# A change to a kernel

A Trainium2 kernel in raw Bass. Each change is traced through the code before it is run; then its result is given, and at the end why.

## The kernel

This version passes the check below. Parts that the changes do not touch are left out, as marked.

~~~python
import math
import concourse.bass as bass
from concourse import mybir
from contextlib import ExitStack
P = 128
FP32 = mybir.dt.float32
I32 = mybir.dt.int32
U32 = mybir.dt.uint32
BF16 = mybir.dt.bfloat16
ALU = mybir.AluOpType
ACT = mybir.ActivationFunctionType
BN_EPS = 1e-5
LN_EPS = 1e-5
def wait(eng, sem, value):
    if value > 0:
        eng.wait_ge(sem, value)
class Chain:
    def __init__(self, eng, sem):
        self.eng, self.sem, self.count = eng, sem, 0
    def mark(self, instruction):
        instruction.then_inc(self.sem, 1)
        self.count += 1
    def join(self):
        self.eng.wait_ge(self.sem, self.count)
    def link(self, instruction):
        self.mark(instruction)
        self.join()
def gnn_kernel(nc, x, src, dst, edge_attr, edge_type, weight, root, bias, gamma, beta, out):
    N, D = x.shape
    E = src.shape[0]
    L, R = weight.shape[0], weight.shape[1]
    assert D == P and edge_attr.shape == (E, D) and L == 2
    CW = 8
    F = -(-N // (P * CW)) * CW
    FE = F
    NC = F // CW
    PV = N - (P - 1) * F
    assert E == N and 0 < PV < F and PV % CW == 0
    FULL = PV // CW
    ROWS = P * (F + 2)
    PADDST = P * (F + 1)
    KEYS = (R + 1) * ROWS
    BIG = float(1 << 22)
    T = P - 1
    H = 4
    W4 = H * D
    NT = -(-E // T)
    NTP = -(-NT // P) * P
    NB = NTP // P
    NG = -(-NT // H)
    FULLB = NT // P
    assert NB == FULLB + 1 and T * (P * FULLB) + T < E
    REST = NT - FULLB * P
    ENDW = E - (T * (NT - 1) - 1)
    HB, XB, SM, OB = 14, 4, 3, 4
    SLOTS = 4
    ZW = 14 * D
    ZN = F * D // ZW
    CZ = -(-((KEYS + P) // P) // ZW)
    KEPT = 34
    ARENA = KEPT * CW * D
    def tiles(g):
        return range(g * H, min(g * H + H, NT))
    ctx = ExitStack()
    with ctx:
        def sb(name, shape, dt=FP32):
            return ctx.enter_context(nc.sbuf_tensor(name, shape, dt))
        def sem(name):
            return ctx.enter_context(nc.semaphore(name))
        def dram(name, shape):
            return nc.dram_tensor(name, shape, FP32, kind="Internal").ap()
        h1_tab = dram("h1_rows", [P * F, D])
        acc = [dram(f"acc_{l}", [P * F, D]) for l in range(L)]
        inv_tab = dram("inv_rows", [P * F + 1, 1])
        key_count = dram("key_count", [KEYS + P, 1])
        spill = dram("spill", [P, (NC - KEPT) * CW * D])
        arena = sb("arena", [P, ARENA])
        chunk_mem = sb("chunk_mem", [P, 2 * SLOTS * CW * D])
        used = {"arena": 0, "chunk": 0}
        def part(which, mem, shape, dt=FP32):
            n = math.prod(shape[1:])
            flat = mem[:, used[which]:used[which] + n]
            used[which] += n
            if dt != FP32:
                flat = flat.bitcast(dt)
            if len(shape) == 3:
                flat = flat.rearrange("p (a b) -> p a b", a=shape[1])
            if len(shape) == 4:
                flat = flat.rearrange("p (a b c) -> p a b c", a=shape[1], b=shape[2])
            return flat
        def early(shape, dt=FP32):
            return part("arena", arena, shape, dt)
        def setup(shape, dt=FP32):
            return part("chunk", chunk_mem, shape, dt)
        ident = sb("ident", [P, P])
        ones = sb("ones", [P, P])
        pidx = sb("pidx", [P, 1])
        pidx_i = sb("pidx_i", [P, 1], I32)
        w_sb = [early([P, R * D]) for l in range(L)]
        root_sb = sb("root_sb", [P, L * D])
        vec = sb("vec", [P, 6])
        bn_col = sb("bn_col", [P, L, 2])
        bn_b = sb("bn_b", [P, 2, D])
        flag_i = sb("flag_i", [1, 1], I32)
        falls = sb("falls", [P, 1])
        zeros = early([P, ZW])
        type_i = setup([P, FE], I32)
        dst_i = setup([P, FE], I32)
        type_f = setup([P, FE])
        dst_x = setup([P, FE + 2])
        dst_f = dst_x[:, 1:FE + 1]
        as_prev = setup([P, FE])
        as_next = setup([P, FE])
        run = setup([P, FE])
        key = setup([P, FE])
        key_i = setup([P, FE], U32)
        add_i = setup([P, FE], U32)
        in_tile = setup([P, FE])
        total = setup([P, FE])
        inv = setup([P, FE])
        eq = setup([P, FE])
        tmp = setup([P, FE])
        zcol = setup([P, FE])
        rank_w = setup([P, P])
        places = setup([P, P])
        places_i = setup([P, P], I32)
        same_key = setup([P, D])
        junk = setup([P, D])
        near_i = sb("near_i", [P, 2], I32)
        tails = sb("tails", [P, 2, R])
        through = sb("through", [P, 2])
        carry_in = sb("carry_in", [P, 2, R])
        row_in = setup([P, 4, P])[0:R]
        row_carry = setup([P, 2, P + 1])[0:R]
        mk_mem = early([P, 2 * R * W4])
        used["mk"] = 0
        def before_mk(shape, dt=FP32):
            return part("mk", mk_mem, shape, dt)
        tm_src = before_mk([P, NB, P + 1], I32)
        tm_dst = before_mk([P, NB, P + 1], I32)
        tm_type = before_mk([P, NB, P + 1], I32)
        tm_inv = before_mk([P, NB, P])
        srcf = before_mk([P, NB, P])
        dstf = before_mk([P, NB, P + 1])
        rank = before_mk([P, NB, P])
        step = before_mk([P, NB, P])
        inside = before_mk([P, NB, P])
        keep = before_mk([P, NB, P])
        kill = before_mk([P, NB, P])
        cont = sb("cont", [P, NB])
        src_t = early([P, NTP], U32)
        idx_t = early([P, NTP], U32)
        dst_t = early([P, NTP])
        ikey_t = early([P, NTP])
        inv_t = early([P, NTP])
        hb = early([P, HB, H, D])
        xb = early([P, XB, H, D])
        mt = early([P, 2, W4])
        rows_b = early([P, NB * P])[:, :].bitcast(BF16).rearrange("p (k b e) -> p k b e", k=2, b=NB)
        ident_b = early([P, P // 2])[:, :].bitcast(BF16)
        mk = mk_mem.rearrange("p (s r n) -> p s r n", s=2, r=R)
        sm = early([P, SM, W4])
        yb = early([P, 2, H, D])
        ob = early([P, OB, H, D])
        st6 = sb("st6", [P, CW, 6])
        mv = sb("mv", [P, CW, 2])
# ... lines 167 to 183 left out
        def pb(name):
            return ctx.enter_context(nc.psum_tensor(name, [P, W4], FP32))
        ps_t = [pb("ps_t0"), pb("ps_t1")]
        ps_y = [pb("ps_y0"), pb("ps_y1")]
        ps_o = [pb("ps_o0"), pb("ps_o1")]
        ps_s = [pb("ps_s0"), pb("ps_s1")]
# ... lines 190 to 192 left out
        dve_slow = sem("dve_slow")
        consts = sem("consts")
        blank = sem("blank")
        tm_in = sem("tm_in")
        idx_in = sem("idx_in")
        params_in = sem("params_in")
        counts_zero = sem("counts_zero")
        acc_zero = [sem("acc_zero0"), sem("acc_zero1")]
        flag_ps = sem("flag_ps")
        falls_ready = sem("falls_ready")
# ... lines 203 to 228 left out
        scat_out = [sem(f"scat_out{s}") for s in range(OB)]
# ... lines 230 to 270 left out
        def row_dma(eng, tile, a, c, semaphore, load):
            n = P if c < FULL else P - 1
            far = bass.AP(a.tensor, c * CW * D, [[F * D, n], [1, CW * D]]).rearrange("p (c d) -> p c d", d=D)
            for lo, hi in ((0, 112), (112, n)):
                o, i = (tile[lo:hi], far[lo:hi]) if load else (far[lo:hi], tile[lo:hi])
                eng.dma_start(o, i).then_inc(semaphore, 16)
        def table_dma(eng, tile, a, c, semaphore, load):
            far = bass.AP(a.tensor, c * CW * D, [[F * D, P], [1, CW * D]])
            near = tile.rearrange("p c d -> p (c d)")
            o, i = (near, far) if load else (far, near)
            eng.dma_start(o, i).then_inc(semaphore, 16)
        def slot_uses(gg, ring):
            return gg // ring + 1
        def tiles_done(gg, ring):
            return sum(len(tiles(k % NG)) for k in range(gg % ring, gg + 1, ring))
        def chunk_uses(c):
            return c // SLOTS + 1
        def xb_parts(g):
            ts = tiles(g)
            a, w = ts[0], len(ts)
            if g == 0:
                return [(1, 113, 0, 1, 0), (113, P, 0, 1, 112), (0, P, 1, w - 1, T - 1)]
            if ts[-1] == NT - 1:
                return [(0, P, a, w - 1, T * a - 1), (0, ENDW, NT - 1, 1, T * (NT - 1) - 1)]
            return [(0, P, a, w, T * a - 1)]
        def xb_count(gg):
            return 16 * sum(len(xb_parts(k % NG)) for k in range(gg % XB, gg + 1, XB))
        @block.sync
        def _(sp):
            sp.wait_ge(blank, 1)
            for near, far in ((tm_src, src), (tm_dst, dst), (tm_type, edge_type)):
                sp.dma_start(near[0:1, 0, 1:P + 1], bass.AP(far.tensor, 0, [[P, 1], [1, P]])).then_inc(tm_in, 16)
                for a, b in ((1, 113), (113, P)):
                    sp.dma_start(near[a:b, 0, :], bass.AP(far.tensor, T * a - 1, [[T, b - a], [1, P + 1]])).then_inc(tm_in, 16)
                sp.dma_start(near[:, 1:FULLB, :],
                             bass.AP(far.tensor, T * P - 1, [[T, P], [T * P, FULLB - 1], [1, P + 1]])).then_inc(tm_in, 16)
                sp.dma_start(near[0:REST - 1, FULLB, :],
                             bass.AP(far.tensor, T * P * FULLB - 1, [[T, REST - 1], [1, P + 1]])).then_inc(tm_in, 16)
                sp.dma_start(near[REST - 1:REST, FULLB, 0:ENDW],
                             bass.AP(far.tensor, T * (NT - 1) - 1, [[P, 1], [1, ENDW]])).then_inc(tm_in, 16)
            for near, far in ((type_i, edge_type), (dst_i, dst)):
                for a, b in ((0, 112), (112, P - 1)):
                    sp.dma_start(near[a:b, :], bass.AP(far.tensor, a * FE, [[FE, b - a], [1, FE]])).then_inc(idx_in, 16)
                sp.dma_start(near[P - 1:P, 0:PV], bass.AP(far.tensor, (P - 1) * FE, [[FE, 1], [1, PV]])).then_inc(idx_in, 16)
            with nc.allow_non_contiguous_dma(reason="single columns, once"):
                sp.dma_start(near_i[1:P, 0:1], bass.AP(dst.tensor, FE - 1, [[FE, P - 1], [1, 1]])).then_inc(idx_in, 16)
                sp.dma_start(near_i[0:P - 1, 1:2], bass.AP(dst.tensor, FE, [[FE, P - 1], [1, 1]])).then_inc(idx_in, 16)
            def edge_rows(g, l):
                gg = l * NG + g
                wait(sp, t_ready, gg - XB + 1)
                for lo, hi, t, w, e in xb_parts(g):
                    j = t - g * H
                    far = bass.AP(edge_attr.tensor, e * D, [[D, hi - lo], [T * D, w], [1, D]])
                    sp.dma_start(xb[lo:hi, gg % XB, j:j + w, :], far).then_inc(xb_in[gg % XB], 16)
# ... lines 325 to 327 left out
            sp.wait_ge(inv_ready, 1)
            sp.dma_start(bass.AP(inv_tab.tensor, 1, [[F, P], [1, F]]), inv[:, :]).then_inc(inv_out, 16)
            sp.wait_ge(inv_out, 32)
            sp.dma_start(tm_inv[:, 0:FULLB, :], bass.AP(inv_tab.tensor, 0, [[T, P], [T * P, FULLB], [1, P]])).then_inc(tminv_in, 16)
            sp.dma_start(tm_inv[0:REST, FULLB, :], bass.AP(inv_tab.tensor, T * P * FULLB, [[T, REST], [1, P]])).then_inc(tminv_in, 16)
            for l in range(L):
                for n in range(NG):
                    if l > 0 or n >= 2:
                        edge_rows(n, l)
                    if l == 0 and n % 3 == 0 and n // 3 < ZN:
                        far = bass.AP(acc[1].tensor, (n // 3) * ZW, [[F * D, P], [1, ZW]])
                        sp.dma_start(far, zeros[:, :]).then_inc(acc_zero[1], 16)
                for s in range(OB):
                    last = max(k for k in range((l + 1) * NG) if k % OB == s)
                    sp.wait_ge(scat_out[s], 16 * tiles_done(last, OB))
                if l == 0:
                    for c in range(NC):
# ... lines 345 to 348 left out
                        wait(sp, h1_out[s], 16 * (c // SLOTS))
                        table_dma(sp, ac[:, s, :, :], acc[0], c, ac_in[s], True)
                else:
                    for s in range(SLOTS):
                        last = max(k for k in range(NC) if k % SLOTS == s)
                        sp.wait_ge(h1_out[s], 16 * chunk_uses(last))
                    for c in range(NC):
# ... lines 356 to 358 left out
                        wait(sp, sT_ps, NC + c - SLOTS + 1)
                        table_dma(sp, ac[:, s, :, :], acc[1], c, ac_in[s], True)
            sp.wait_ge(hT_ps, 2 * NC)
            for c in range(NC):
# ... lines 363 to 365 left out
                if c >= KEPT:
                    k = c - KEPT
                    if k < 2:
                        sp.wait_ge(spill_out[0], 16 * ((NC - KEPT + 1) // 2))
                        sp.wait_ge(spill_out[1], 16 * ((NC - KEPT) // 2))
                    else:
                        sp.wait_ge(fT_ps, 2 * (c - 1))
                    sp.dma_start(spare[:, k % 2, :], spill[:, k * CW * D:(k + 1) * CW * D]).then_inc(spill_in[k % 2], 16)
            for s in range(SLOTS):
                last = max(k for k in range(NC) if k % SLOTS == s)
                sp.wait_ge(f_out[s], 32 * chunk_uses(last))
        @block.gpsimd
        def _(pool):
            own = Chain(pool, pool_own)
            gp = nc.gpsimd
            own.link(gp.memset(ident[:, :], 0.0))
            gp.affine_select(out=ident[:, :], in_=ident[:, :], compare_op=ALU.not_equal, fill=1.0, base=0,
                             pattern=[[-1, P]], channel_multiplier=1).then_inc(consts, 1)
            own.link(gp.memset(rank_w[:, :], float(2 * P + 1)))
            gp.affine_select(out=rank_w[:, :], in_=rank_w[:, :], compare_op=ALU.is_gt, fill=1.0, base=0,
                             pattern=[[-1, P]], channel_multiplier=1).then_inc(consts, 1)
            gp.iota(places_i[:, :], pattern=[[-1, P]], base=P, channel_multiplier=0).then_inc(consts, 1)
            gp.iota(pidx_i[:, :], pattern=[[0, 1]], base=0, channel_multiplier=1).then_inc(consts, 1)
            def at(ap):
                return bass.IndirectOffsetOnAxis(ap=ap, axis=0)
            def gather(g, t, l):
                gg = l * NG + g
                if t == g * H:
                    wait(pool, tr_ps, gg - HB + 1)
                pool.indirect_dma_start(out=hb[:, gg % HB, t - g * H, :], out_offset=None, in_=(x, h1_tab)[l],
                                        in_offset=at(src_t[:, t:t + 1])).then_inc(got[gg % HB], 16)
            def scatter(g, t, l, add):
                gg = l * NG + g
                if t == g * H:
                    pool.wait_ge(ob_ready, gg + 1)
                how = {"compute_op": ALU.add} if add else {}
                pool.indirect_dma_start(out=acc[l], out_offset=at(idx_t[:, t:t + 1]), in_=ob[:, gg % OB, t - g * H, :],
                                        in_offset=None, bounds_check=N - 1, oob_is_err=False, **how).then_inc(scat_out[gg % OB], 16)
            def scatter_alone(g, t, l):
                gg = l * NG + g
                j = t - g * H
                if j > 0:
                    pool.wait_ge(scat_out[gg % OB], 16 * (tiles_done(gg, OB) - len(tiles(g)) + j))
                elif gg > 0:
                    pool.wait_ge(scat_out[(gg - 1) % OB], 16 * tiles_done(gg - 1, OB))
                scatter(g, t, l, True)
            pool.wait_ge(src_ready, 1)
            for g in range(HB):
                for t in tiles(g):
                    gather(g, t, 0)
            def layers(put):
                for l in range(L):
                    if l == 0:
                        pool.wait_ge(acc_zero[0], 16 * ZN)
                        pool.wait_ge(idx_ready, 1)
                    else:
                        for s in range(SLOTS):
                            last = max(k for k in range(NC) if k % SLOTS == s)
                            pool.wait_ge(h1_out[s], 16 * chunk_uses(last))
                        for g in range(HB):
                            for t in tiles(g):
                                gather(g, t, l)
                        pool.wait_ge(acc_zero[1], 16 * ZN)
                    for g in range(NG):
                        for j in range(H):
                            if g + HB < NG and j < len(tiles(g + HB)):
                                gather(g + HB, (g + HB) * H + j, l)
                            if j < len(tiles(g)):
                                put(g, g * H + j, l)
            pool.wait_ge(flag_ready, 1)
            unsorted = pool.value_load(flag_i[0:1, 0:1], min_val=0, max_val=1)
            with pool.If(unsorted > 0):
                pool.wait_ge(cidx_ready, 1)
                pool.wait_ge(counts_zero, 16 * CZ)
                for j in range(FE):
                    wait(pool, counted, 16 * j)
                    pool.indirect_dma_start(out=key_count, out_offset=at(add_i[:, j:j + 1]), in_=in_tile[:, j:j + 1],
                                            in_offset=None, compute_op=ALU.add).then_inc(counted, 16)
                pool.wait_ge(counted, 16 * FE)
                for j in range(FE):
                    pool.indirect_dma_start(out=total[:, j:j + 1], out_offset=None, in_=key_count,
                                            in_offset=at(key_i[:, j:j + 1])).then_inc(cnt_got, 16)
                layers(scatter_alone)
            with pool.Else():
                layers(lambda g, t, l: scatter(g, t, l, False))
        @block.vector
        def _(dve):
# ... lines 453 to 456 left out
            v.memset(tm_dst[:, FULLB, :], PADDST)
            v.memset(tm_dst[0:1, 0, 0:1], -1)
            v.memset(near_i[:, :], -1)
            v.memset(type_i[:, :], R)
            v.memset(dst_i[:, :], PADDST).then_inc(blank, 1)
            v.memset(zeros[:, :], 0.0).then_inc(blank, 1)
            v.memset(xb[:, 0:2, :, :], 0.0)
            v.memset(tm_inv[:, :, :], 0.0).then_inc(blank, 1)
            v.memset(zcol[:, :], 0.0)
            own.link(v.memset(ones[:, :], 1.0))
            v.memset(inside[:, :, 1:P], 1.0)
            v.memset(inside[:, :, 0:1], 0.0)
            v.memset(step[:, :, 0:1], 0.0)
            v.memset(keep[:, :, 0:1], 0.0)
            v.memset(keep[:, :, 1:2], 1.0)
            dve.wait_ge(tm_in, 16 * 18)
            v.tensor_copy(srcf[:, :, :], tm_src[:, :, 0:P])
            own.link(v.tensor_copy(dstf[:, :, :], tm_dst[:, :, :]))
            dve.sem_inc(cols_ready, 1)
            v.tensor_copy(rows_b[:, 1, :, :], tm_type[:, :, 0:P])
            own.link(v.tensor_tensor_reduce(out=kill[:, :, 1:P], in0=dstf[:, :, 0:T], in1=dstf[:, :, 1:P], scale=1.0, scalar=0.0,
                                            op0=ALU.subtract, op1=ALU.max, accum_out=falls[:, 0:1]))
            own.link(v.tensor_scalar(falls[:, :], falls[:, :], 0.0, None, ALU.is_gt))
            dve.sem_inc(falls_ready, 1)
            own.link(v.tensor_tensor(step[:, :, 1:P], dstf[:, :, 1:P], dstf[:, :, 0:T], ALU.not_equal))
            v.tensor_copy(keep[:, :, 2:P], step[:, :, 2:P])
            own.link(v.tensor_tensor_scan(rank[:, :, :].rearrange("p b e -> p (b e)"), inside[:, :, :].rearrange("p b e -> p (b e)"),
                                          step[:, :, :].rearrange("p b e -> p (b e)"), 0.0, ALU.mult, ALU.add))
            v.tensor_copy(rows_b[:, 0, :, 1:P], rank[:, :, 1:P])
            v.tensor_copy(rows_b[:, 0, :, 0:1], rank[:, :, T:P])
            own.link(v.tensor_tensor(cont[:, :].unsqueeze(2), dstf[:, :, P:P + 1], dstf[:, :, T:P], ALU.is_equal))
            for b in range(NB):
                own.mark(v.tensor_scalar(kill[:, b, :], dstf[:, b, 0:P], dstf[:, b, T:P], cont[:, b:b + 1], ALU.is_equal, ALU.mult))
            own.join()
            own.link(v.scalar_tensor_tensor(keep[:, :, :], kill[:, :, :], 0.5, keep[:, :, :], ALU.is_lt, ALU.mult))
            own.link(v.scalar_tensor_tensor(keep[:, :, :], dstf[:, :, 0:P], -BIG, keep[:, :, :], ALU.add, ALU.mult))
            dve.sem_inc(cols_ready, 1)
            dve.wait_ge(cols_ps, 1)
            v.tensor_copy(src_t[:, :], ps_t[0][:, :]).then_inc(src_ready, 1)
            own.link(v.tensor_copy(dst_t[:, :], ps_t[1][:, :]))
            dve.wait_ge(flag_ps, 1)
            v.tensor_scalar(flag_i[:, :], ps_s[0][0:1, 0:1], 0.5, None, ALU.is_gt).then_inc(flag_ready, 1)
            dve.wait_ge(cols_ps, 2)
            v.tensor_copy(ikey_t[:, :], ps_o[0][:, :])
            own.link(v.tensor_scalar(idx_t[:, :], ps_y[0][:, :], BIG, None, ALU.add))
            dve.wait_ge(consts, 4)
            v.tensor_copy(ident_b[:, :], ident[:, :])
            v.tensor_copy(pidx[:, :], pidx_i[:, :])
            own.link(v.tensor_copy(places[:, :], places_i[:, :]))
            v.memset(places[:, 0:1], 0.0)
            dve.wait_ge(idx_in, 16 * 8)
            v.tensor_copy(dst_x[:, 0:1], near_i[:, 0:1])
            v.tensor_copy(dst_x[:, FE + 1:FE + 2], near_i[:, 1:2])
            v.tensor_copy(type_f[:, :], type_i[:, :])
            own.link(v.tensor_copy(dst_f, dst_i[:, :]))
            v.tensor_tensor(as_prev[:, :], dst_x[:, 0:FE], dst_f, ALU.is_equal)
            own.link(v.tensor_tensor(as_next[:, :], dst_x[:, 2:FE + 2], dst_f, ALU.is_equal))
            ways = ((as_prev[:, :], slice(None), FE - 1), (as_next[:, :], slice(None, None, -1), 0))
            def scan(to, same, add, initial, way):
                return v.tensor_tensor_scan(to[:, way], same[:, way], add[:, way], initial, ALU.mult, ALU.add)
            for w, (same, way, end) in enumerate(ways):
                own.link(scan(run[:, :], same, zcol[:, :], 1.0, way))
                own.link(v.tensor_copy(through[:, w:w + 1], run[:, end:end + 1]))
            for r in range(R):
                own.link(v.tensor_scalar(eq[:, :], type_f[:, :], float(r), None, ALU.is_equal))
                for w, (same, way, end) in enumerate(ways):
                    own.link(scan(run[:, :], same, eq[:, :], 0.0, way))
# ... lines 524 to 526 left out
            dve.wait_ge(rows_ps, 1)
            own.link(v.tensor_copy(row_in[:, :, :].rearrange("r k p -> r (k p)"), ps_y[1][0:R, :]))
            own.link(scan(row_carry[:, 0, 1:P + 1], row_in[:, 2, :], row_in[:, 0, :], 0.0, slice(None)))
            own.link(scan(row_carry[:, 1, 0:P], row_in[:, 3, :], row_in[:, 1, :], 0.0, slice(None, None, -1)))
            dve.sem_inc(carries_ready, 1)
            dve.wait_ge(carries_ps, 1)
            own.link(v.tensor_copy(carry_in[:, :, :].rearrange("p w r -> p (w r)"), ps_s[1][:, 0:2 * R]))
            own.link(v.memset(total[:, :], -1.0))
            for r in range(R):
                own.link(v.tensor_scalar(eq[:, :], type_f[:, :], float(r), None, ALU.is_equal))
                for w, (same, way, end) in enumerate(ways):
                    own.link(scan(run[:, :], same, eq[:, :], carry_in[:, w, r:r + 1], way))
                    own.link(v.tensor_tensor(tmp[:, :], run[:, :], eq[:, :], ALU.mult))
                    own.link(v.tensor_tensor(total[:, :], total[:, :], tmp[:, :], ALU.add))
            dve.wait_ge(flag_ready, 1)
            unsorted = dve.value_load(flag_i[0:1, 0:1], min_val=0, max_val=1)
            with dve.If(unsorted > 0):
                slow = Chain(dve, dve_slow)
                slow.link(v.scalar_tensor_tensor(key[:, :], type_f[:, :], float(ROWS), dst_f, ALU.mult, ALU.add))
                slow.link(v.tensor_copy(key_i[:, :], key[:, :]))
                dve.sem_inc(keys_ready, 1)
                def over_equal(col, weights, how, val, n):
                    dve.wait_ge(keyb_ps, n + 1)
                    slow.link(v.tensor_scalar(same_key[:, :], ps_t[n % 2][:, 0:D], col, None, ALU.is_equal))
                    dve.sem_inc(keyb_read, 1)
                    slow.link(v.tensor_tensor_reduce(out=junk[:, :], in0=same_key[:, :], in1=weights[:, :], scale=1.0, scalar=0.0,
                                                     op0=ALU.mult, op1=how, accum_out=val))
                for j in range(FE):
                    over_equal(key[:, j:j + 1], rank_w, ALU.add, in_tile[:, j:j + 1], j)
                slow.link(v.tensor_scalar(eq[:, :], in_tile[:, :], float(2 * P), None, ALU.is_lt))
                slow.link(v.tensor_scalar(tmp[:, 0:1], pidx[:, 0:1], float(KEYS), None, ALU.add))
                slow.link(v.tensor_scalar(run[:, :], key[:, :], tmp[:, 0:1], None, ALU.subtract))
                slow.link(v.tensor_tensor(run[:, :], run[:, :], eq[:, :], ALU.mult))
                slow.link(v.tensor_scalar(run[:, :], run[:, :], tmp[:, 0:1], None, ALU.add))
                v.tensor_copy(add_i[:, :], run[:, :]).then_inc(cidx_ready, 1)
                for t in range(NTP):
                    over_equal(dst_t[:, t:t + 1], places, ALU.max, ikey_t[:, t:t + 1], FE + t)
                dve.sem_inc(rep_ready, 1)
                firsts = keep[:, :, :].rearrange("p b t -> p (b t)")
                slow.link(v.tensor_scalar(firsts, ikey_t[:, :], pidx[:, 0:1], float(P), ALU.add, ALU.is_equal))
                slow.link(v.scalar_tensor_tensor(firsts, dst_t[:, :], -BIG, firsts, ALU.add, ALU.mult))
                slow.link(v.tensor_scalar(idx_t[:, :], firsts, BIG, None, ALU.add))
                dve.wait_ge(rep_ps, 1)
                slow.link(v.tensor_copy(rows_b[:, 0, :, :].rearrange("p b e -> p (b e)"), ps_y[0][:, :]))
                slow.link(v.memset(ikey_t[0:1, :], -1.0))
                dve.wait_ge(cnt_got, 16 * FE)
            dve.sem_inc(idx_ready, 1)
            dve.sem_inc(meta_ready, 1)
            own.link(v.tensor_scalar(total[:, :], total[:, :], 1.0, None, ALU.max))
            v.reciprocal(inv[:, :], total[:, :]).then_inc(inv_ready, 1)
            dve.wait_ge(inv_ps, 1)
            own.link(v.tensor_copy(inv_t[:, :], ps_y[0][:, :]))
            own.link(v.memset(inv_t[0:1, :], 1.0))
            def flat(ap):
                return ap.rearrange("p c d -> p (c d)")
            def group_stats(g):
                dve.wait_ge(got[g % HB], 16 * tiles_done(g, HB))
                w = len(tiles(g))
                for j in range(w):
                    own.mark(v.bn_stats(st6[:, j, :], hb[:, g % HB, j, :]))
                own.join()
                for j in range(w):
                    own.mark(v.bn_aggr(mv[:, j, :], st6[:, j, :]))
                own.join()
                v.tensor_scalar(ve[:, 0:w], mv[:, 0:w, 1], LN_EPS, None, ALU.add).then_inc(ve_ready, 1)
            def group_scales(g):
                w = len(tiles(g))
                wait(dve, h_ready, g - 1)
                dve.wait_ge(sd_ready, g + 1)
                own.link(v.reciprocal(rstd[:, g % 2, 0:w], sd[:, 0:w]))
                v.scalar_tensor_tensor(nmr[:, g % 2, 0:w], mv[:, 0:w, 0], -1.0, rstd[:, g % 2, 0:w],
                                       ALU.mult, ALU.mult).then_inc(rs_ready, 1)
            def edge_sum(g, l):
                gg = l * NG + g
# ... lines 601 to 603 left out
                if l == 0:
                    dve.wait_ge(h_ready, g + 1)
                    dve.wait_ge(xb_in[gg % XB], xb_count(gg))
                    v.tensor_tensor(flat(h4), flat(h4), flat(x4), ALU.add).then_inc(t_ready, 1)
                else:
                    dve.wait_ge(got[gg % HB], 16 * tiles_done(gg, HB))
                    own.link(v.tensor_tensor(h4, h4, bn_b[:, 0, :].unsqueeze(1).to_broadcast([P, w, D]), ALU.mult))
                    own.link(v.tensor_tensor(h4, h4, bn_b[:, 1, :].unsqueeze(1).to_broadcast([P, w, D]), ALU.add))
                    dve.wait_ge(xb_in[gg % XB], xb_count(gg))
                    v.scalar_tensor_tensor(flat(h4), flat(h4), 0.0, flat(x4), ALU.max, ALU.add).then_inc(t_ready, 1)
            def by_type(g, l):
                gg = l * NG + g
                n = len(tiles(g)) * D
                dve.wait_ge(types_ps, gg + 1)
                dve.wait_ge(m_ready, gg + 1)
                wait(dve, y_ps, gg - 1)
                for r in range(R):
                    ins = v.scalar_tensor_tensor(mk[:, gg % 2, r, 0:n], ps_type[gg % 2][:, 0:n], float(r), mt[:, gg % 2, 0:n],
                                                 ALU.is_equal, ALU.mult)
                ins.then_inc(mk_ready, 1)
            def same_node(g, l):
                gg = l * NG + g
                if gg >= SM:
                    k = gg - SM
                    dve.wait_ge(o_ps, (k // NG) * NT + tiles(k % NG)[-1] + 1)
                dve.wait_ge(keys_ps, gg + 1)
                for t in tiles(g):
                    c = slice((t - g * H) * D, (t - g * H + 1) * D)
                    ins = v.tensor_scalar(sm[:, gg % SM, c], ps_key[:, c], ikey_t[:, t:t + 1], inv_t[:, t:t + 1],
                                          ALU.is_equal, ALU.mult)
                ins.then_inc(s_ready, 1)
            for l in range(L):
# ... lines 636 to 646 left out
                def row_stats(c):
                    s = c % SLOTS
                    dve.wait_ge(xc_in[s], 32 * chunk_uses(c))
                    for j in range(CW):
                        own.mark(v.bn_stats(st6[:, j, :], xc[:, s, j, :]))
                    own.join()
                    for j in range(CW):
                        own.mark(v.bn_aggr(mv[:, j, :], st6[:, j, :]))
                    own.join()
                    v.tensor_scalar(ve[:, :], mv[:, :, 1], LN_EPS, None, ALU.add).then_inc(nve_ready, 1)
                def row_scales(c):
                    wait(dve, nh_ready, c - 1)
                    dve.wait_ge(nsd_ready, c + 1)
                    own.link(v.reciprocal(rstd[:, c % 2, :], sd[:, :]))
                    v.scalar_tensor_tensor(nmr[:, c % 2, :], mv[:, :, 0], -1.0, rstd[:, c % 2, :], ALU.mult, ALU.mult).then_inc(nrs_ready, 1)
                def add_own(c, l=l):
                    s = c % SLOTS
                    cc = l * NC + c
                    dve.wait_ge(ac_in[s], 16 * (l * chunk_uses(NC - 1 - (NC - 1 - s) % SLOTS) + chunk_uses(c)))
                    for q in range(2):
                        dve.wait_ge(own_ps, 2 * cc + q + 1)
                        rows = flat(ac[:, s, q * H:q * H + H, :])
                        v.tensor_tensor(rows, rows, ps_o[q][:, :], ALU.add).then_inc(sum_ready, 1)
                def features(c):
                    n = P if c < FULL else P - 1
                    for q in range(2):
                        if l == 0:
                            dve.wait_ge(sT_ps, c + 1)
                            rows = ps_s[q][:, :]
                        else:
                            dve.wait_ge(keep_ready, 2 * c + q + 1)
                            rows = (kept[:, c, :] if c < KEPT else spare[:, (c - KEPT) % 2, :])[:, q * W4:(q + 1) * W4]
                        ins = v.bn_stats(bstat[:, 2 * c + q, :], rows.rearrange("p (w d) -> p w d", d=D)[:, :, 0:n])
                        ins.then_inc(stat_read, 1)
# ... lines 681 to 691 left out
                own.link(v.bn_aggr(bmv[:, :], bstat[:, :, :].rearrange("p n k -> p (n k)")))
                v.tensor_scalar(bsd[:, :], bmv[:, 1:2], BN_EPS, None, ALU.add).then_inc(bn_var, 1)
                own.link(v.tensor_tensor(mean_b[:, :], bmv[:, 0:1], vec[:, 3 * l:3 * l + 1], ALU.add))
                own.link(v.tensor_tensor(dev_b[:, :], vec[:, 3 * l:3 * l + 1], mean_b[:, :], ALU.subtract))
                dve.wait_ge(bn_sd, l + 1)
                own.link(v.reciprocal(brs[:, :], bsq[:, :]))
                own.link(v.tensor_tensor(bn_col[:, l, 0:1], brs[:, :], vec[:, 3 * l + 1:3 * l + 2], ALU.mult))
                v.scalar_tensor_tensor(bn_col[:, l, 1:2], dev_b[:, :], bn_col[:, l, 0:1], vec[:, 3 * l + 2:3 * l + 3],
                                       ALU.mult, ALU.add).then_inc(bn_ready, 1)
                if l == 0:
                    dve.wait_ge(bnb_ps, 1)
                    own.link(v.tensor_copy(bn_b[:, :, :].rearrange("p k d -> p (k d)"), ps_o[0][:, 0:2 * D]))
                    dve.sem_inc(bnb_ready, 1)
            for c in range(NC):
                s = c % SLOTS
                dve.wait_ge(x_in[s], 32 * chunk_uses(c))
                for q in range(2):
                    dve.wait_ge(fT_ps, 2 * c + q + 1)
                    rows = flat(xc[:, s, q * H:q * H + H, :])
                    v.tensor_tensor(rows, rows, ps_t[q][:, :], ALU.add).then_inc(f_ready, 1)
        @block.scalar
        def _(act):
            a_ = nc.scalar
            act.wait_ge(blank, 2)
            for a in range(ZN):
                act.dma_start(bass.AP(acc[0].tensor, a * ZW, [[F * D, P], [1, ZW]]), zeros[:, :]).then_inc(acc_zero[0], 16)
                if a == 0:
                    for l in range(L):
                        with nc.allow_non_contiguous_dma(reason="single columns, once"):
                            for k, p in enumerate((bias, gamma, beta)):
                                act.dma_start(vec[:, 3 * l + k:3 * l + k + 1],
                                              p[l, :].rearrange("(d u) -> d u", u=1)).then_inc(params_in, 16)
                        act.dma_start(w_sb[l][:, :].rearrange("d (r o) -> d r o", r=R),
                                      weight[l].rearrange("r d o -> d r o")).then_inc(params_in, 16)
                        act.dma_start(root_sb[:, l * D:(l + 1) * D], root[l]).then_inc(params_in, 16)
                    act.dma_start(bass.AP(inv_tab.tensor, 0, [[1, 1], [1, 1]]), zeros[0:1, 0:1]).then_inc(inv_out, 16)
            n = (KEYS + P) // P
            counts = key_count.rearrange("(p c) u -> p (c u)", p=P)
            for a in range(0, n, ZW):
                b = min(n, a + ZW)
                act.dma_start(counts[:, a:b], zeros[:, 0:b - a]).then_inc(counts_zero, 16)
            def root_of(g):
                w = len(tiles(g))
                act.wait_ge(ve_ready, g + 1)
                a_.activation(sd[:, 0:w], ve[:, 0:w], ACT.Sqrt).then_inc(sd_ready, 1)
            def normalised(g):
                act.wait_ge(rs_ready, g + 1)
                for j in range(len(tiles(g))):
                    row = hb[:, g % HB, j, :]
                    ins = a_.activation(row, row, ACT.Relu, scale=rstd[:, g % 2, j:j + 1], bias=nmr[:, g % 2, j:j + 1])
                ins.then_inc(h_ready, 1)
            def message(g, l):
                gg = l * NG + g
                n = len(tiles(g)) * D
                act.wait_ge(tr_ps, gg + 1)
                wait(act, mk_ready, gg - 1)
                a_.activation(mt[:, gg % 2, 0:n], ps_turn[:, 0:n], ACT.Relu).then_inc(m_ready, 1)
            def products_out(g, l):
                gg = l * NG + g
                w = len(tiles(g))
                act.wait_ge(y_ps, gg + 1)
                if gg >= 2:
                    act.wait_ge(o_ps, ((gg - 2) // NG) * NT + tiles((gg - 2) % NG)[-1] + 1)
                a_.activation(yb[:, gg % 2, 0:w, :].rearrange("p w d -> p (w d)"), ps_y[gg % 2][:, 0:w * D],
                              ACT.Copy).then_inc(yb_ready, 1)
            def carry(g, j, l):
                t = g * H + j
                if t >= NT - 1:
                    return
                gg = l * NG + g
                n = l * NG + (t + 1) // H
                act.wait_ge(o_ps, l * NT + t + 1)
                act.wait_ge(yb_ready, n + 1)
                a_.activation(yb[0:1, n % 2, (t + 1) % H, :], ps_o[gg % 2][0:1, j * D:(j + 1) * D], ACT.Copy).then_inc(carried, 1)
            def sums_out(g, l):
                gg = l * NG + g
                w = len(tiles(g))
                act.wait_ge(o_ps, l * NT + tiles(g)[-1] + 1)
                if gg >= OB:
                    act.wait_ge(scat_out[gg % OB], 16 * tiles_done(gg - OB, OB))
                a_.activation(ob[:, gg % OB, 0:w, :].rearrange("p w d -> p (w d)"), ps_o[gg % 2][:, 0:w * D],
                              ACT.Copy).then_inc(ob_ready, 1)
            for l in range(L):
# ... lines 775 to 792 left out
                def own_rows(c, l=l):
                    cc = l * NC + c
                    for q in range(2):
                        act.wait_ge(hT_ps, cc + 1)
                        wait(act, own_ps, 2 * (cc - 2) + q + 1)
                        part_ = ht[:, c % 2, q * W4:(q + 1) * W4]
                        if l == 0:
                            ins = a_.activation(part_, ps_t[q][:, :], ACT.Copy)
                        else:
                            ins = a_.activation(part_, ps_t[q][:, :], ACT.Relu, scale=bn_col[:, 0, 0:1], bias=bn_col[:, 0, 1:2])
                        ins.then_inc(hT_ready, 1)
                def rows_scaled(c):
                    s = c % SLOTS
                    act.wait_ge(nrs_ready, c + 1)
                    for j in range(CW):
                        row = xc[:, s, j, :]
                        ins = a_.activation(row, row, ACT.Relu, scale=rstd[:, c % 2, j:j + 1], bias=nmr[:, c % 2, j:j + 1])
                    ins.then_inc(nh_ready, 1)
                def store_sums(c):
                    s = c % SLOTS
                    act.wait_ge(sum_ready, 2 * c + 2)
                    table_dma(act, ac[:, s, :, :], h1_tab, c, h1_out[s], False)
# ... lines 815 to 829 left out
                for c in range(NC + 3):
                    if l == 0:
# ... lines 832 to 838 left out
                        if c < NC:
                            rows_scaled(c)
                    else:
                        if c < NC:
                            own_rows(c)
# ... lines 844 to 848 left out
            for c in range(NC + 1):
                if c < NC:
                    k = c - KEPT
                    if k >= 0:
                        act.wait_ge(spill_in[k % 2], 16 * (k // 2 + 1))
                    sums = kept[:, c, :] if k < 0 else spare[:, k % 2, :]
                    for q in range(2):
                        part_ = sums[:, q * W4:(q + 1) * W4]
                        a_.activation(part_, part_, ACT.Identity, scale=bn_col[:, 1, 0:1], bias=bn_col[:, 1, 1:2]).then_inc(aff_ready, 1)
                if c >= 1:
                    s = (c - 1) % SLOTS
                    act.wait_ge(f_ready, 2 * c)
                    row_dma(act, xc[:, s, :, :], out, c - 1, f_out[s], False)
        @block.tensor
        def _(pe):
            te = nc.tensor
            def on_all(to, col):
                return te.matmul(to, col.to_broadcast([P, P]), ident[:, :], start=True, stop=True)
            def cols(bank, of):
                for b in range(NB):
                    last = te.transpose(bank[:, b * P:(b + 1) * P], of[:, b, 0:P], ident[:, :])
                return last
            pe.wait_ge(consts, 4)
            pe.wait_ge(cols_ready, 1)
            cols(ps_t[0], srcf)
            cols(ps_t[1], dstf).then_inc(cols_ps, 1)
            pe.wait_ge(falls_ready, 1)
            te.matmul(ps_s[0][:, 0:1], ones[:, :], falls[:, :], start=True, stop=True).then_inc(flag_ps, 1)
            pe.wait_ge(cols_ready, 2)
            cols(ps_o[0], rank)
            cols(ps_y[0], keep).then_inc(cols_ps, 1)
            pe.wait_ge(tails_ready, 1)
            for w in range(2):
                te.matmul(ps_y[1][0:R, w * P:(w + 1) * P], tails[:, w, :], ident[:, :], start=True, stop=True)
                last = te.matmul(ps_y[1][0:R, (2 + w) * P:(3 + w) * P], through[:, w:w + 1].to_broadcast([P, R]), ident[:, :],
                                 start=True, stop=True)
            last.then_inc(rows_ps, 1)
            pe.wait_ge(carries_ready, 1)
# ... lines 887 to 891 left out
            with pe.If(unsorted > 0):
                pe.wait_ge(keys_ready, 1)
                for n in range(FE + NTP):
                    wait(pe, keyb_read, n - 1)
                    col = key[:, n:n + 1] if n < FE else dst_t[:, n - FE:n - FE + 1]
                    on_all(ps_t[n % 2][:, 0:D], col).then_inc(keyb_ps, 1)
                pe.wait_ge(keyb_read, FE + NTP)
                pe.wait_ge(rep_ready, 1)
                cols(ps_y[0], ikey_t[:, :].rearrange("p (b t) -> p b t", b=NB)).then_inc(rep_ps, 1)
            pe.wait_ge(tminv_in, 32)
            cols(ps_y[0], tm_inv).then_inc(inv_ps, 1)
            pe.wait_ge(params_in, 16 * 5 * L)
            pe.wait_ge(meta_ready, 1)
            def turn(g, l):
                gg = l * NG + g
                pe.wait_ge(t_ready, gg + 1)
                wait(pe, m_ready, gg)
                for j in range(len(tiles(g))):
                    last = te.transpose(ps_turn[:, j * D:(j + 1) * D], hb[:, gg % HB, j, :], ident[:, :])
                last.then_inc(tr_ps, 1)
            def spread(bank, k, g):
                for t in tiles(g):
                    j = t - g * H
                    last = te.matmul(bank[:, j * D:(j + 1) * D], ident_b[:, t % P:t % P + 1].to_broadcast([P, P]),
                                     rows_b[:, k, t // P, :], start=True, stop=True)
                return last
            def types(g, l):
                gg = l * NG + g
                wait(pe, mk_ready, gg - 1)
                spread(ps_type[gg % 2], 1, g).then_inc(types_ps, 1)
            def keys(g, l):
                gg = l * NG + g
                wait(pe, s_ready, gg)
                spread(ps_key, 0, g).then_inc(keys_ps, 1)
# ... lines 926 to 963 left out
                def rows_turned(c, l=l):
                    cc = l * NC + c
                    s = c % SLOTS
                    if l == 0:
                        pe.wait_ge(nh_ready, c + 1)
                    else:
                        pe.wait_ge(xc_in[s], 32 * chunk_uses(NC - 1 - (NC - 1 - s) % SLOTS) + 16 * chunk_uses(c))
                    wait(pe, hT_ready, 2 * cc)
                    for j in range(CW):
                        last = te.transpose(ps_t[j // H][:, (j % H) * D:(j % H + 1) * D], xc[:, s, j, :], ident[:, :])
                    last.then_inc(hT_ps, 1)
                def own_product(c, l=l):
                    cc = l * NC + c
                    for q in range(2):
                        pe.wait_ge(hT_ready, 2 * cc + q + 1)
                        wait(pe, sum_ready, 2 * (cc - 1) + q + 1)
                        for j in range(H):
                            k = (q * H + j) * D
                            last = te.matmul(ps_o[q][:, j * D:(j + 1) * D], ht[:, c % 2, k:k + D], root_sb[:, l * D:(l + 1) * D],
                                             start=True, stop=True)
                        last.then_inc(own_ps, 1)
                def sums_turned(c, l=l):
                    cc = l * NC + c
                    s = c % SLOTS
                    pe.wait_ge(sum_ready, 2 * cc + 2)
                    if l == 0:
                        wait(pe, stat_read, 2 * c)
                    else:
                        pe.wait_ge(stat_read, 2 * NC)
                        wait(pe, keep_ready, 2 * c)
                    for j in range(CW):
                        last = te.transpose(ps_s[j // H][:, (j % H) * D:(j % H + 1) * D], ac[:, s, j, :], ident[:, :])
                    last.then_inc(sT_ps, 1)
# ... lines 997 to 1021 left out
_INS = ['x', 'src', 'dst', 'edge_attr_128', 'edge_type_8', 'L0_gnn_weight', 'L0_gnn_root', 'L0_gnn_bias',
        'L0_gnn_bn_gamma', 'L0_gnn_bn_beta']
def kernel(**inputs):
# ... lines 1025 to 1030 left out
    for name in _INS:
        a = _np.ascontiguousarray(inputs[name])
        arrays[f"in_{name}_dram"] = a
        args.append(nc.dram_tensor(f"in_{name}_dram", a.shape, _mybir.dt.from_np(a.dtype), kind="ExternalInput").ap())
    out = nc.dram_tensor("out_0_dram", inputs["x"].shape, _mybir.dt.float32, kind="ExternalOutput").ap()
# ... lines 1036 to 1039 left out
~~~

## The check

Each version is built for the chip and then run in the instruction-level simulator with its race detector on. The run must end, and the outputs must be finite and agree with the reference within bounds. A version can fail by a data race, a semaphore race, a deadlock, NaN or inf, wrong values, a read of memory that it has not written, or a refusal by the build. The simulator fills memory that was never written with NaN and refuses most reads of bytes that still belong to an earlier tile.

## Change 1, to the kernel above

~~~diff
--- before.py
+++ after.py
@@ -40,7 +40,7 @@
     ROWS = P * (F + 2)
     PADDST = P * (F + 1)
     KEYS = (R + 1) * ROWS
-    BIG = float(1 << 22)
+    SPARE_ROW = P * F
     T = P - 1
     H = 4
     W4 = H * D
@@ -70,7 +70,7 @@
         def dram(name, shape):
             return nc.dram_tensor(name, shape, FP32, kind="Internal").ap()
         h1_tab = dram("h1_rows", [P * F, D])
-        acc = [dram(f"acc_{l}", [P * F, D]) for l in range(L)]
+        acc = [dram(f"acc_{l}", [ROWS, D]) for l in range(L)]
         inv_tab = dram("inv_rows", [P * F + 1, 1])
         key_count = dram("key_count", [KEYS + P, 1])
         spill = dram("spill", [P, (NC - KEPT) * CW * D])
@@ -124,6 +124,9 @@
         rank_w = setup([P, P])
         places = setup([P, P])
         places_i = setup([P, P], I32)
+        spare_i = setup([P, P], I32)
+        spare_row = setup([P, P])
+        spare_col = setup([P, 1])
         same_key = setup([P, D])
         junk = setup([P, D])
         near_i = sb("near_i", [P, 2], I32)
@@ -384,6 +387,7 @@
             own.link(gp.memset(rank_w[:, :], float(2 * P + 1)))
             gp.affine_select(out=rank_w[:, :], in_=rank_w[:, :], compare_op=ALU.is_gt, fill=1.0, base=0,
                              pattern=[[-1, P]], channel_multiplier=1).then_inc(consts, 1)
+            gp.iota(spare_i[:, :], pattern=[[1, P]], base=SPARE_ROW, channel_multiplier=0).then_inc(consts, 1)
             gp.iota(places_i[:, :], pattern=[[-1, P]], base=P, channel_multiplier=0).then_inc(consts, 1)
             gp.iota(pidx_i[:, :], pattern=[[0, 1]], base=0, channel_multiplier=1).then_inc(consts, 1)
             def at(ap):
@@ -400,7 +404,7 @@
                     pool.wait_ge(ob_ready, gg + 1)
                 how = {"compute_op": ALU.add} if add else {}
                 pool.indirect_dma_start(out=acc[l], out_offset=at(idx_t[:, t:t + 1]), in_=ob[:, gg % OB, t - g * H, :],
-                                        in_offset=None, bounds_check=N - 1, oob_is_err=False, **how).then_inc(scat_out[gg % OB], 16)
+                                        in_offset=None, **how).then_inc(scat_out[gg % OB], 16)
             def scatter_alone(g, t, l):
                 gg = l * NG + g
                 j = t - g * H
@@ -416,7 +420,7 @@
             def layers(put):
                 for l in range(L):
                     if l == 0:
-                        pool.wait_ge(acc_zero[0], 16 * ZN)
+                        pool.wait_ge(acc_zero[0], 16 * ZN + 16)
                         pool.wait_ge(idx_ready, 1)
                     else:
                         for s in range(SLOTS):
@@ -425,7 +429,7 @@
                         for g in range(HB):
                             for t in tiles(g):
                                 gather(g, t, l)
-                        pool.wait_ge(acc_zero[1], 16 * ZN)
+                        pool.wait_ge(acc_zero[1], 16 * ZN + 16)
                     for g in range(NG):
                         for j in range(H):
                             if g + HB < NG and j < len(tiles(g + HB)):
@@ -469,6 +473,8 @@
             v.memset(step[:, :, 0:1], 0.0)
             v.memset(keep[:, :, 0:1], 0.0)
             v.memset(keep[:, :, 1:2], 1.0)
+            dve.wait_ge(consts, 5)
+            own.mark(v.tensor_copy(spare_row[:, :], spare_i[:, :]))
             dve.wait_ge(tm_in, 16 * 18)
             v.tensor_copy(srcf[:, :, :], tm_src[:, :, 0:P])
             own.link(v.tensor_copy(dstf[:, :, :], tm_dst[:, :, :]))
@@ -489,7 +495,9 @@
                 own.mark(v.tensor_scalar(kill[:, b, :], dstf[:, b, 0:P], dstf[:, b, T:P], cont[:, b:b + 1], ALU.is_equal, ALU.mult))
             own.join()
             own.link(v.scalar_tensor_tensor(keep[:, :, :], kill[:, :, :], 0.5, keep[:, :, :], ALU.is_lt, ALU.mult))
-            own.link(v.scalar_tensor_tensor(keep[:, :, :], dstf[:, :, 0:P], -BIG, keep[:, :, :], ALU.add, ALU.mult))
+            spares = spare_row[:, :].unsqueeze(1).to_broadcast([P, NB, P])
+            own.link(v.tensor_tensor(kill[:, :, :], dstf[:, :, 0:P], spares, ALU.subtract))
+            own.link(v.tensor_tensor(keep[:, :, :], kill[:, :, :], keep[:, :, :], ALU.mult))
             dve.sem_inc(cols_ready, 1)
             dve.wait_ge(cols_ps, 1)
             v.tensor_copy(src_t[:, :], ps_t[0][:, :]).then_inc(src_ready, 1)
@@ -498,10 +506,10 @@
             v.tensor_scalar(flag_i[:, :], ps_s[0][0:1, 0:1], 0.5, None, ALU.is_gt).then_inc(flag_ready, 1)
             dve.wait_ge(cols_ps, 2)
             v.tensor_copy(ikey_t[:, :], ps_o[0][:, :])
-            own.link(v.tensor_scalar(idx_t[:, :], ps_y[0][:, :], BIG, None, ALU.add))
-            dve.wait_ge(consts, 4)
+            own.link(v.tensor_copy(pidx[:, :], pidx_i[:, :]))
+            own.link(v.tensor_scalar(spare_col[:, :], pidx[:, :], float(SPARE_ROW), None, ALU.add))
+            own.link(v.tensor_scalar(idx_t[:, :], ps_y[0][:, :], spare_col[:, 0:1], None, ALU.add))
             v.tensor_copy(ident_b[:, :], ident[:, :])
-            v.tensor_copy(pidx[:, :], pidx_i[:, :])
             own.link(v.tensor_copy(places[:, :], places_i[:, :]))
             v.memset(places[:, 0:1], 0.0)
             dve.wait_ge(idx_in, 16 * 8)
@@ -564,8 +572,8 @@
                 dve.sem_inc(rep_ready, 1)
                 firsts = keep[:, :, :].rearrange("p b t -> p (b t)")
                 slow.link(v.tensor_scalar(firsts, ikey_t[:, :], pidx[:, 0:1], float(P), ALU.add, ALU.is_equal))
-                slow.link(v.scalar_tensor_tensor(firsts, dst_t[:, :], -BIG, firsts, ALU.add, ALU.mult))
-                slow.link(v.tensor_scalar(idx_t[:, :], firsts, BIG, None, ALU.add))
+                slow.link(v.scalar_tensor_tensor(firsts, dst_t[:, :], spare_col[:, 0:1], firsts, ALU.subtract, ALU.mult))
+                slow.link(v.tensor_scalar(idx_t[:, :], firsts, spare_col[:, 0:1], None, ALU.add))
                 dve.wait_ge(rep_ps, 1)
                 slow.link(v.tensor_copy(rows_b[:, 0, :, :].rearrange("p b e -> p (b e)"), ps_y[0][:, :]))
                 slow.link(v.memset(ikey_t[0:1, :], -1.0))
@@ -725,6 +733,8 @@
                                       weight[l].rearrange("r d o -> d r o")).then_inc(params_in, 16)
                         act.dma_start(root_sb[:, l * D:(l + 1) * D], root[l]).then_inc(params_in, 16)
                     act.dma_start(bass.AP(inv_tab.tensor, 0, [[1, 1], [1, 1]]), zeros[0:1, 0:1]).then_inc(inv_out, 16)
+            for l in range(L):
+                act.dma_start(bass.AP(acc[l].tensor, SPARE_ROW * D, [[2 * D, P], [1, 2 * D]]), zeros[:, 0:2 * D]).then_inc(acc_zero[l], 16)
             n = (KEYS + P) // P
             counts = key_count.rearrange("(p c) u -> p (c u)", p=P)
             for a in range(0, n, ZW):
@@ -868,7 +878,7 @@
                 for b in range(NB):
                     last = te.transpose(bank[:, b * P:(b + 1) * P], of[:, b, 0:P], ident[:, :])
                 return last
-            pe.wait_ge(consts, 4)
+            pe.wait_ge(consts, 5)
             pe.wait_ge(cols_ready, 1)
             cols(ps_t[0], srcf)
             cols(ps_t[1], dstf).then_inc(cols_ps, 1)
~~~

### Trace

1. Hunks in order.
- `BIG` is replaced by `SPARE_ROW = P * F`.
- `acc` grows from `[P * F, D]` to `[ROWS, D]`, with `ROWS = P * (F + 2)`.
- New `setup` parts in `chunk_mem`: `spare_i` and `spare_row` `[P, P]`, `spare_col` `[P, 1]`.
- Pool: one more `iota`, incrementing `consts`.
- Pool `scatter`: `bounds_check=N - 1, oob_is_err=False` is removed.
- Pool `layers`: the `acc_zero[0]` and `acc_zero[1]` waits become `16 * ZN + 16`.
- DVE: `consts` wait of 5 and a copy into `spare_row`. `keep` is now built from `kill` and `spares`. `idx_t` adds `spare_col`. The `pidx` copy moves up.
- DVE slow path: the same substitution.
- ACT: one zeroing DMA per layer over the spare rows, incrementing `acc_zero[l]`.
- PE: `consts` wait is 5.

2. Sizes. N is not printed, but the assertions constrain it. `ZN = F * D // ZW` is F/14, and `NB * P` must fit a `W4` = 512 bank. N = 50000 satisfies the printed asserts and is used as an example: F = 392, NC = 49, PV = 216, NT = 394, NB = 4. Then `SPARE_ROW` = 50176, `PADDST` = 50304, `ROWS` = 50432. `chunk_mem` holds 2·4·8·128 = 8192 floats. The setup parts take 16·392 + 2 + 384 + 256 + 512 + 258 = 7684, and the change adds 257, giving 7941. There is room for this size, by 251 floats (about 1 KiB).

3. `consts`. Can a waiter pass early or never? Pool increments it for `ident`, `rank_w`, `spare_i`, `places_i` and `pidx_i`, five in all. DVE and PE wait for 5. Pool waits only on its own chain before those five, so DVE blocking earlier closes no cycle. `blank` has already been incremented above that point, so the SP loads still start. The earlier wait of 5 also covers the moved `pidx` copy and the `ident_b` copy.

4. New operands on DVE. `own.mark(v.tensor_copy(spare_row...))` is covered by the next `own.link`, which joins the full count, so `spare_row` is visible before `spares` is read. `kill` is overwritten after the linked `keep` operation that read it, and the product into `keep` follows another link. `spare_col` is made from `pidx` through two links and then used as a `[P, 1]` scalar. The `idx_t` operation has one tensor input in PSUM and a pointer scalar in SBUF, which the Trainium skill's VectorE page permits. All values stay far below 2^24, so fp32 is exact.

5. Index arithmetic. Before the transpose, kept entries hold `dst - (50176 + e)` and dropped ones hold 0. After it, partition e of `idx_t` adds 50176 + e. A kept edge yields `dst`, and a dropped one yields 50176 + e. For the first tile, e = 0 has `keep` 0 and gives 50176. For the last tile, trailing pads equal column P, so `cont` is 1 and `kill` drops them to spare rows. In the slow path `firsts` may keep one pad, giving 50304, below 50432. No index is out of bounds even without the bounds check.

6. Uniqueness inside one DMA. Dropped rows differ by partition, and 50304 = 50176 + 128 lies outside 50176..50303. So one scatter never names a spare row twice.

7. Zeroing. The destination starts at row 50176 with 128 strides of two rows: rows 50176..50431, exactly the tail. `zeros[:, 0:256]` matches and `blank` ≥ 2 precedes it. `acc_zero[l]` then totals 16·ZN + 16, which Pool waits for in full, so no partial count is accepted there. For layer 1, SP and ACT both increment it, and the wait needs all of them. `table_dma` reads only rows up to 50175, so spare contents never reach the output.

8. Slow path across DMAs. Does one scatter's spare write meet another's? `scatter_alone` waits for `scat_out[gg % OB]` up to the preceding tile when j > 0, or for the preceding group's full count when j = 0. Every accumulate is therefore serialised, and the shared spare rows are ordered.

9. Fast path across DMAs. `layers(lambda g, t, l: scatter(g, t, l, False))` has no such wait. For group 0, Pool waits for `ob_ready` ≥ 1 once at t = 0, then issues t = 0, 1, 2, 3 with gathers between, none waiting on a scatter. At t = 0, partition 0 is dropped and writes row 50176. At t = 1, `keep[:, :, 0:1]` is 0 again, so partition 0 writes row 50176 too. This holds for t = 2, t = 3 and every later tile, whatever the data: e = 0 is always dropped. Any repeated destination in a tile adds more dropped rows, such as 50176 + 5 whenever partition 5 is dropped in two tiles.

10. Does anything order those two writes? The next group's `ob_ready` comes from `sums_out`, which waits for `scat_out` only when gg ≥ OB, and then only for group gg − 4. Inside a group, and between neighbouring groups, no completion wait exists. The Trainium skill's DMA page states that two DMAs on the same engine and queue are not ordered as to their writes, and that only the completion semaphore orders them. Pool issue order is thus not enough. Before the change, dropped entries had index 2^22, above `N - 1`, and the bounds check suppressed the write. Kept rows were disjoint across tiles because `kill` removes a node continuing into the next tile. The removed check had therefore kept unordered scatters on disjoint bytes, and the spare rows make them overlap.

11. Which path runs? `flag_i` depends on whether `dst` falls anywhere, and `setup_inputs` is not printed. The main design (carry rows, tiles of 127, plain scatters) serves sorted `dst`, with the `If` as fallback, so the fast path is likelier. The overwritten values are never read, so numbers would stay right and the fault is a write-write race in DRAM.

12. Left-out lines: `edge_sum`, `node_sums`, `products` and `keep_sums` are partly hidden, as is any other `acc_zero` or `consts` wait. Nothing rests on them.

13. Weighing. Indices, space, counts and operand rules close. The one finding is step 9: unordered scatters to row 50176 on every pair of neighbouring tiles in the sorted path. It would be spared if the inputs take the serialised path, or if the detector regards one queue's writes as ordered. The forecast is a data race in DRAM on the spare rows of `acc[0]`.

Verdict before the run: it fails with a data race (chance of passing: 36 in 100).

### Result

The version failed with a data race.

~~~text
RaceCondition: Single-core race (core 0)
WRITE(acc_0) without proper synchronization with prior op WRITE(acc_0) that updates scat_out0 to 16, but this WRITE only waited on scat_out0 >= 0. Both are SDMA packets (numbered per (queue, engine) ring, over the whole run, in the order their producers registered them): prior is packet #57 on SWDGE queue 0 (qPoolDynamic) engine 0; current is packet #59 on SWDGE queue 0 (qPoolDynamic) engine 0: same ring (engine 0), but no packet from #57 up to (not including) #59 carries DMB or WB, and a bit on the later packet itself orders nothing before it. Remedy: DMB or WB on the earlier packet (or one b [cut]
Prior Instruction I-9869 :  PL DMACopy out=[dt.float32@acc_0_set:[[128, 50432], [1, 128]]] in=[dt.float32@arena_set+27968:[[34816, 128], [1, 128]], dt.uint32@arena_set+12544:[[34816, 128], [1, 1]], R[Pool_last_index_9867]] queue=qPoolDynamic mode=Copy oob_is_err=True cce_op=AluOpType.bypass single_packet=False ant_dge_precooked=False  update:S[scat_out0]+=16
Current Instruction I-9875 :  PL DMACopy out=[dt.float32@acc_0_set:[[128, 50432], [1, 128]]] in=[dt.float32@arena_set+28096:[[34816, 128], [1, 128]], dt.uint32@arena_set+12545:[[34816, 128], [1, 1]], R[Pool_last_index_9873]] queue=qPoolDynamic mode=Copy oob_is_err=True cce_op=AluOpType.bypass single_packet=False ant_dge_precooked=False  update:S[scat_out0]+=16
~~~

## Trying a fix

Steps 9 and 10 found this. Packets #57 and #59, I-9869 and I-9875, are tile 0 and tile 1 scatters: source offsets 27968 and 28096, index columns 12544 and 12545. The second waited only on scat_out0 >= 0. Each plain scatter must await its predecessor's completion, as in `scatter_alone`.

~~~diff
--- before.py
+++ after.py
@@ -406,5 +406,5 @@
                 pool.indirect_dma_start(out=acc[l], out_offset=at(idx_t[:, t:t + 1]), in_=ob[:, gg % OB, t - g * H, :],
                                         in_offset=None, **how).then_inc(scat_out[gg % OB], 16)
-            def scatter_alone(g, t, l):
+            def scatter_alone(g, t, l, add=True):
                 gg = l * NG + g
                 j = t - g * H
@@ -413,5 +413,5 @@
                 elif gg > 0:
                     pool.wait_ge(scat_out[(gg - 1) % OB], 16 * tiles_done(gg - 1, OB))
-                scatter(g, t, l, True)
+                scatter(g, t, l, add)
             pool.wait_ge(src_ready, 1)
             for g in range(HB):
@@ -452,5 +452,5 @@
                 layers(scatter_alone)
             with pool.Else():
-                layers(lambda g, t, l: scatter(g, t, l, False))
+                layers(lambda g, t, l: scatter_alone(g, t, l, False))
         @block.vector
         def _(dve):
~~~

Each scatter now waits for the preceding tile's full count on its group's semaphore, or for the preceding group's total, so writes to shared spare rows are ordered in both layers. No storage or index changes. The awaited scatters were already issued, so no cycle arises, and later increments follow the wait. A residual risk is a fault in left-out overlays of `chunk_mem` or `zeros` that the race hid. Passing is likely. Chance of passing: 90 in 100.

The patched version passed the check.

The run confirms that the completion waits remove the race and expose no second fault on the plain path; the `If` path did not run, and the patched version was not run on a chip. The patch cures the fault by ordering whole scatters, though only their spare rows meet: every tile writes row 50176, while kept rows were already disjoint. It gives up all overlap between scatters. "Each plain scatter must await its predecessor's completion" is too strong: spare rows of each tile's own, in `spare_row` and `idx_t`, with `acc` enlarged to hold them, would by the code also do on the plain path.

## Why change 1 failed

The case is decided by the rule on the Trainium skill's DMA page, which the message bears out: issue order on one ring does not order two writes, and the completion semaphore does. Before the change, `bounds_check=N - 1` discarded the dropped lanes and `kill` kept the other rows disjoint across tiles, so no order was needed.

On a chip the unordered writes are real, but `table_dma` reads only rows below `P * F`, so by the code only the checker objects (not run).

The trace in hindsight. The forecast of the failure was right, and steps 9 and 10 decided it. Step 2's F, though not its exact N, is confirmed: `acc_0` is printed with 50432 rows, which gives F = 392 and `SPARE_ROW` 50176. The setup sum of 7684, then 7941 of 8192, recounts correctly. Step 11 inferred the sorted path because `setup_inputs` is not printed; `mode=Copy` and `AluOpType.bypass` settle that the plain scatter ran. Step 13's doubt about one queue counting as ordered is settled by "same ring" in the message. The trace named no second fault, and the patched version passed without showing one.

To carry over. When a bounds check that dropped masked lanes of an indirect scatter is replaced by dummy rows, check that scatters in flight together never share a dummy row, since one DMA queue does not order their writes.
